# A change to a kernel

A Trainium2 kernel in raw Bass. Each change is traced through the code before it is run; then its result is given, and at the end why.

## The inputs

From the reference program:

~~~python
kernel_name = 'mk_conv_preact_d1_conv_nchw256_r4_8531d2'
_drawn_inputs = setup_inputs
def setup_inputs(seed: int=0):
    np.random.seed(seed)
    _w = jnp.asarray
    def _rec_inputs():
        import jax
        import jax.numpy as jnp
        _gk = jax.random.key(seed)
        x = -0.0003929 + 0.9999 * jax.random.normal(jax.random.fold_in(_gk, 1), (16, 64, 16, 16), jnp.float32)
        return x
    x = _rec_inputs()
    def _L0_conv_setup():
        import jax, jax.numpy as jnp
        import numpy as np
        HEADS = 8
        DIM_HEAD = 16
        key = jax.random.key(seed)
        k1, k2, k3, k4 = jax.random.split(key, 4)
        dim, hidden = (64, HEADS * DIM_HEAD)
        x = jax.random.normal(k1, (16, dim, 16, 16), dtype=jnp.float32)
        w_qkv = jax.random.normal(k2, (hidden * 3, dim), dtype=jnp.float32) * (1.0 / np.sqrt(dim))
        w_out = jax.random.normal(k3, (dim, hidden), dtype=jnp.float32) * (1.0 / np.sqrt(hidden))
        b_out = jax.random.normal(k4, (dim,), dtype=jnp.float32) * 0.01
        return {'x': x, 'w_qkv': w_qkv, 'w_out': w_out, 'b_out': b_out}
    _L0_conv_all = _L0_conv_setup()
    _L0_conv_in = {k: v for k, v in _L0_conv_all.items() if k in ('w_qkv', 'w_out', 'b_out')}
    del _L0_conv_all
    return {'x': x, 'L0_conv_w_qkv': _L0_conv_in['w_qkv'], 'L0_conv_w_out': _L0_conv_in['w_out'], 'L0_conv_b_out': _L0_conv_in['b_out']}
def setup_inputs(seed=0):
    import zlib
    import numpy as np
    out = dict(_drawn_inputs(seed))
    spreads = {}
    factors = {'L0_conv_b_out': 5.426}
    for name, (base, spread) in spreads.items():
        noise = np.random.default_rng([zlib.crc32(name.encode()), seed]).standard_normal(out[name].shape)
        drawn = base * np.exp(spread * noise) if base else spread * noise
        out[name] = jnp.asarray(drawn.astype(out[name].dtype))
    for name, factor in factors.items():
        out[name] = (out[name] * factor).astype(out[name].dtype)
    return out
~~~

## The kernel

This version passes the check below.

~~~python
import concourse.bass as bass
from concourse import mybir
from contextlib import ExitStack
def attention_kernel(nc, x, w_qkv, w_out, b_out, y):
    F32, BF16 = mybir.dt.float32, mybir.dt.bfloat16
    ALU = mybir.AluOpType
    EXP = mybir.ActivationFunctionType.Exp
    X = mybir.AxisListType.X
    BATCH, C, N = x.shape
    HID = w_out.shape[1]
    HEADS, DH = 8, HID // 8
    PAIRS = BATCH // 2
    CH = N // 128
    EPS = 1e-5
    PER_GROUP = 2
    STATS = [[0], [1], [2, 3], [4, 5], [6, 7]]
    GROUPS = [[0, 1, 2], [3, 4, 5], [6, 7]]
    LOADS = [[0], [1], [2, 3], [4, 5], [6, 7]]
    WARM = 9
    group_of = {p: g for g, ps in enumerate(GROUPS) for p in ps}
    load_of = {p: i for i, ps in enumerate(LOADS) for p in ps}
    with ExitStack() as ctx:
        def sb(name, shape, dt=F32):
            return ctx.enter_context(nc.sbuf_tensor(name, shape, dt))
        def bank(name):
            return ctx.enter_context(nc.psum_tensor(name + "_bank", [128, 512], F32))
        def sem(name):
            return ctx.enter_context(nc.semaphore(name))
        ident = sb("ident", [128, 128])
        neg_half = sb("neg_half", [128, 64, 2])
        head_mask = sb("head_mask", [128, HEADS])
        eps_row = sb("eps_row", [128, 2, 2])
        neg_power = sb("neg_power", [128, 2])
        zeros = sb("zeros", [128, 512], BF16)
        scrap = sb("scrap", [128, 1])
        wk = sb("wk", [HID, 2, C])
        wq = sb("wq", [HID, C])
        wv = sb("wv", [HID, 2, C])
        wo = sb("wo", [C, HID])
        bias = sb("bias", [128, 1])
        wkT = sb("wkT", [128, 2, HID])
        woM = sb("woM", [HID, HEADS, C])
        G = sb("G", [128, HEADS, C])
        x_sb = sb("x_sb", [128, PAIRS, N])
        xn = sb("xn", [128, PAIRS, N])
        stats6 = sb("stats6", [128, PAIRS, 6])
        mv = sb("mv", [128, PAIRS, 2])
        gmv = sb("gmv", [128, PAIRS, 2])
        dev = sb("dev", [128, PAIRS])
        var = sb("var", [128, PAIRS])
        rstd = sb("rstd", [128, PAIRS])
        nmax = sb("nmax", [128, BATCH])
        psum_d = sb("psum_d", [128, BATCH])
        rsum = sb("rsum", [128, BATCH])
        P = sb("P", [128, BATCH, N])
        PT = sb("PT", [128, PAIRS, 2, CH, HID])
        xT = sb("xT", [128, PAIRS, CH, 128])
        AT = sb("AT", [128, PAIRS, HID])
        BT = sb("BT", [128, PAIRS, HID])
        B = sb("B", [HID, PAIRS, 2, C])
        MT = sb("MT", [128, PAIRS, 2, C])
        y_sb = sb("y_sb", [128, PAIRS, N])
        k_bank = [bank("k0"), bank("k1")]
        pt_bank = [bank("pt0"), bank("pt1")]
        xt_bank = bank("xt")
        at_bank = bank("at")
        chain_bank = bank("chain")
        y_bank = bank("y")
        y_banks = {p: y_bank for p in range(PAIRS)}
        for i, p in enumerate(GROUPS[-1]):
            y_banks[p] = [k_bank[0], k_bank[1], y_bank][i % 3]
        x_in = [sem(f"x_in{i}") for i in range(len(LOADS))]
        wk_in, wq_in, wv_in, wo_in, bias_in = (sem(n) for n in ("wk_in", "wq_in", "wv_in", "wo_in", "bias_in"))
        zeros_set, ident_set, half_set, mask_set, misc_set, mt_zero, wk_zero = (
            sem(n) for n in ("zeros_set", "ident_set", "half_set", "mask_set", "misc_set", "mt_zero", "wk_zero"))
        wkT_ps, wkT_set, woT_ps, woM_set, g_ps, g_set = (
            sem(n) for n in ("wkT_ps", "wkT_set", "woT_ps", "woM_set", "g_ps", "g_set"))
        bn_done = sem("bn_done")
        mv_done = sem("mv_done")
        gmean_ps = sem("gmean_ps")
        gmv_done = sem("gmv_done")
        dev_done = sem("dev_done")
        var_done = sem("var_done")
        rstd_done = sem("rstd_done")
        xn_done = sem("xn_done")
        k_ps = sem("k_ps")
        max_done = sem("max_done")
        exp_done = sem("exp_done")
        xt_ps = sem("xt_ps")
        xt_done = sem("xt_done")
        pt_ps = sem("pt_ps")
        pt_done = sem("pt_done")
        at_ps = sem("at_ps")
        at_done = sem("at_done")
        bt_ps = sem("bt_ps")
        bt_done = sem("bt_done")
        rsum_done = sem("rsum_done")
        b_ps = sem("b_ps")
        b_done = sem("b_done")
        m_ps = sem("m_ps")
        m_done = [sem("m_done0"), sem("m_done1")]
        y_ps = sem("y_ps")
        y_done = sem("y_done")
        y_out = sem("y_out")
        x_v = x.rearrange("(p two) c n -> (two c) p n", two=2)
        y_v = y.rearrange("(p two) c n -> (two c) p n", two=2)
        block = ctx.enter_context(nc.Block())
        @block.sync
        def _(sp):
            for i, ps in enumerate(LOADS):
                sp.dma_start(x_sb[:, ps[0]:ps[-1] + 1, :], x_v[:, ps[0]:ps[-1] + 1, :]).then_inc(x_in[i], 16)
            for p in range(PAIRS):
                sp.wait_ge(y_done, p + 1)
                sp.dma_start(y_v[:, p, :], y_sb[:, p, :]).then_inc(y_out, 16)
            sp.wait_ge(y_out, 16 * PAIRS)
        @block.gpsimd
        def _(pool):
            def set_const(tile, value, *selects):
                nc.gpsimd.memset(tile, value).then_inc(misc_set, 1)
                steps[0] += 1
                for base, mult, pattern in selects:
                    pool.wait_ge(misc_set, steps[0])
                    last = nc.gpsimd.affine_select(out=tile, in_=tile, compare_op=ALU.is_ge, fill=0.0, base=base,
                                                   pattern=pattern, channel_multiplier=mult)
                    last.then_inc(misc_set, 1)
                    steps[0] += 1
                pool.wait_ge(misc_set, steps[0])
            steps = [0]
            nc.gpsimd.memset(zeros[:, :], 0.0).then_inc(zeros_set, 1)
            nc.gpsimd.memset(wkT[:, :, :], 0.0).then_inc(wk_zero, 1)
            set_const(ident[:, :], 1.0, (0, 1, [[-1, 128]]), (0, -1, [[1, 128]]))
            pool.nop().then_inc(ident_set, 1)
            set_const(neg_half[:, :, :], -1.0 / PER_GROUP, (0, 1, [[-2, 64], [0, 2]]), (1, -1, [[2, 64], [0, 2]]))
            set_const(neg_power[:, :], -0.5)
            set_const(eps_row[:, :, 0], 0.0)
            set_const(eps_row[:, :, 1], -EPS)
            pool.nop().then_inc(half_set, 1)
            set_const(head_mask[:, :], 1.0, (0, 1, [[-DH, HEADS]]), (DH - 1, -1, [[DH, HEADS]]))
            pool.nop().then_inc(mask_set, 1)
            def inverse_std(p):
                pool.wait_ge(var_done, p + 1)
                nc.gpsimd.tensor_tensor(rstd[:, p:p + 1], var[:, p:p + 1], neg_power[:, 0:1],
                                        ALU.pow).then_inc(rstd_done, 1)
            for p in range(PAIRS):
                inverse_std(p)
                if p == 1:
                    nc.gpsimd.memset(MT[:, :, :, :], 0.0).then_inc(mt_zero, 1)
        @block.scalar
        def _(act):
            act.dma_start(wk[:, 0, :], w_qkv[HID:2 * HID, :]).then_inc(wk_in, 16)
            act.dma_start(wk[:, 1, :], w_qkv[HID:2 * HID, :]).then_inc(wk_in, 16)
            act.dma_start(wo[:, :], w_out).then_inc(wo_in, 16)
            act.dma_start(wv[:, 0, :], w_qkv[2 * HID:3 * HID, :]).then_inc(wv_in, 16)
            act.dma_start(wv[:, 1, :], w_qkv[2 * HID:3 * HID, :]).then_inc(wv_in, 16)
            act.dma_start(wq[:, :], w_qkv[0:HID, :]).then_inc(wq_in, 16)
            act.dma_start(bias[0:C, :], b_out).then_inc(bias_in, 16)
            act.dma_start(bias[C:128, :], b_out).then_inc(bias_in, 16)
            act.wait_ge(zeros_set, 1)
            nc.scalar.activation(scrap[:, :], zeros[:, 0:1], EXP)
            act.wait_ge(wkT_ps, 1)
            act.wait_ge(wk_zero, 1)
            for half in range(2):
                rows = slice(C * half, C * half + C)
                nc.scalar.copy(wkT[rows, half, :], pt_bank[0][rows, 0:HID]).then_inc(wkT_set, 1)
            def exps(p):
                act.wait_ge(max_done, p + 1)
                for half in range(2):
                    b = 2 * p + half
                    nc.scalar.activation(P[:, b, :], k_bank[p % 2][:, half * N:(half + 1) * N], EXP,
                                         bias=nmax[:, b:b + 1], accum_out=psum_d[:, b:b + 1]).then_inc(exp_done, 1)
            def copy_pt(p):
                act.wait_ge(pt_ps, p + 1)
                nc.scalar.copy(PT[:, p, :, :, :], pt_bank[p % 2][:, :]).then_inc(pt_done, 1)
            def copy_xt(p):
                act.wait_ge(xt_ps, p + 1)
                nc.scalar.copy(xT[:, p, :, :], xt_bank[:, 0:CH * 128]).then_inc(xt_done, 1)
            def copy_at(g):
                ps = GROUPS[g]
                act.wait_ge(at_ps, ps[-1] + 1)
                nc.scalar.copy(AT[:, ps[0]:ps[-1] + 1, :], at_bank[:, 0:len(ps) * HID]).then_inc(at_done, 1)
            def copy_m(g, half):
                ps = GROUPS[g]
                rows = slice(C * half, C * half + C)
                act.wait_ge(m_ps, g + 1)
                act.wait_ge(mt_zero, 1)
                nc.scalar.copy(MT[rows, ps[0]:ps[-1] + 1, half, :],
                               chain_bank[rows, 0:len(ps) * C]).then_inc(m_done[half], 1)
            for s in range(PAIRS + 3):
                if s < PAIRS:
                    copy_xt(s)
                    exps(s)
                if 0 <= s - 1 < PAIRS:
                    copy_pt(s - 1)
                for g, ps in enumerate(GROUPS):
                    if ps[-1] == s - 2:
                        copy_at(g)
                        copy_m(g, 1)
        @block.vector
        def _(dve):
            def moments(p):
                dve.wait_ge(x_in[load_of[p]], 16)
                nc.vector.bn_stats(stats6[:, p, :], x_sb[:, p, :]).then_inc(bn_done, 1)
                dve.wait_ge(bn_done, p + 1)
                nc.vector.bn_aggr(mv[:, p, :], stats6[:, p, :]).then_inc(mv_done, 1)
            def variances(i):
                ps = STATS[i]
                lo, hi = ps[0], ps[-1] + 1
                dve.wait_ge(gmean_ps, i + 1)
                nc.vector.tensor_tensor(gmv[:, lo:hi, :], at_bank[:, 2 * lo:2 * hi], eps_row[:, 0:hi - lo, :],
                                        ALU.add).then_inc(gmv_done, 1)
                dve.wait_ge(gmv_done, i + 1)
                nc.vector.tensor_tensor(dev[:, lo:hi], mv[:, lo:hi, 0], gmv[:, lo:hi, 0],
                                        ALU.add).then_inc(dev_done, 1)
                dve.wait_ge(dev_done, i + 1)
                for p in ps:
                    nc.vector.scalar_tensor_tensor(var[:, p:p + 1], dev[:, p:p + 1], dev[:, p:p + 1], gmv[:, p, 1:2],
                                                   ALU.mult, ALU.subtract).then_inc(var_done, 1)
            def normalise(p):
                dve.wait_ge(rstd_done, p + 1)
                nc.vector.tensor_scalar(xn[:, p, :], x_sb[:, p, :], gmv[:, p, 0:1], rstd[:, p:p + 1],
                                        ALU.add, ALU.mult).then_inc(xn_done, 1)
            def maxima(p):
                dve.wait_ge(k_ps, p + 1)
                nc.vector.tensor_reduce(nmax[:, 2 * p:2 * p + 2], k_bank[p % 2][:, :].rearrange("d (h n) -> d h n", h=2),
                                        X, ALU.max, negate=True).then_inc(max_done, 1)
            def copy_bt(g):
                ps = GROUPS[g]
                dve.wait_ge(bt_ps, g + 1)
                nc.vector.tensor_copy(BT[:, ps[0]:ps[-1] + 1, :],
                                      chain_bank[:, 0:len(ps) * HID]).then_inc(bt_done, 1)
            def inverse_sums(g):
                lo, hi = 2 * GROUPS[g][0], 2 * GROUPS[g][-1] + 2
                dve.wait_ge(exp_done, hi)
                nc.vector.reciprocal(rsum[:, lo:hi], psum_d[:, lo:hi]).then_inc(rsum_done, 1)
            def scale_b(g):
                ps = GROUPS[g]
                n = 2 * len(ps)
                dve.wait_ge(b_ps, g + 1)
                dve.wait_ge(rsum_done, g + 1)
                nc.vector.tensor_tensor(B[:, ps[0]:ps[-1] + 1, :, :].rearrange("d p h o -> d (p h) o"),
                                        chain_bank[:, 0:n * C].rearrange("d (b o) -> d b o", b=n),
                                        rsum[:, 2 * ps[0]:2 * ps[0] + n].unsqueeze(2).to_broadcast([128, n, C]),
                                        ALU.mult).then_inc(b_done, 1)
            def copy_m(g, half):
                ps = GROUPS[g]
                rows = slice(C * half, C * half + C)
                dve.wait_ge(m_ps, g + 1)
                dve.wait_ge(mt_zero, 1)
                nc.vector.tensor_copy(MT[rows, ps[0]:ps[-1] + 1, half, :],
                                      chain_bank[rows, 0:len(ps) * C]).then_inc(m_done[half], 1)
            def residual(p):
                dve.wait_ge(y_ps, p + 1)
                if p == 0:
                    dve.wait_ge(bias_in, 32)
                nc.vector.scalar_tensor_tensor(y_sb[:, p, :], y_banks[p][:, 0:N], bias[:, :], x_sb[:, p, :],
                                               ALU.add, ALU.add).then_inc(y_done, 1)
            moments(0)
            moments(1)
            variances(0)
            moments(2)
            normalise(0)
            variances(1)
            moments(3)
            dve.wait_ge(woT_ps, 1)
            dve.wait_ge(mask_set, 1)
            nc.vector.tensor_tensor(woM[:, :, :], pt_bank[1][:, 0:C].unsqueeze(1).to_broadcast([128, HEADS, C]),
                                    head_mask[:, :].unsqueeze(2).to_broadcast([128, HEADS, C]),
                                    ALU.mult).then_inc(woM_set, 1)
            normalise(1)
            for s in range(PAIRS + 6):
                if s < PAIRS:
                    maxima(s)
                if s == 0:
                    variances(2)
                if s in (0, 1):
                    moments(4 + 2 * s)
                    moments(5 + 2 * s)
                    normalise(2 + s)
                    variances(3 + s)
                    if s == 0:
                        dve.wait_ge(g_ps, 1)
                        nc.vector.tensor_copy(G[:, :, :], chain_bank[:, :]).then_inc(g_set, 1)
                elif s + 2 < PAIRS:
                    normalise(s + 2)
                for g, ps in enumerate(GROUPS):
                    if ps[-1] == s - 2:
                        copy_bt(g)
                        inverse_sums(g)
                        scale_b(g)
                        copy_m(g, 0)
                        for p in ps:
                            residual(p)
        @block.tensor
        def _(pe):
            def transpose_x(p):
                pe.wait_ge(xn_done, p + 1)
                if p >= 1:
                    pe.wait_ge(xt_done, p)
                for ch in range(CH):
                    last = nc.tensor.transpose(xt_bank[:, ch * 128:(ch + 1) * 128],
                                               xn[:, p, ch * 128:(ch + 1) * 128], ident[:, :])
                last.then_inc(xt_ps, 1)
            def keys(p):
                pe.wait_ge(xn_done, p + 1)
                if p == 0:
                    pe.wait_ge(wkT_set, 2)
                if p >= 2:
                    pe.wait_ge(exp_done, 2 * (p - 1))
                for half in range(2):
                    last = nc.tensor.matmul(k_bank[p % 2][:, half * N:(half + 1) * N], wkT[:, half, :], xn[:, p, :],
                                            start=True, stop=True)
                last.then_inc(k_ps, 1)
            def transpose_p(p):
                pe.wait_ge(exp_done, 2 * p + 2)
                if p == 1:
                    pe.wait_ge(woM_set, 1)
                if p >= 2:
                    pe.wait_ge(pt_done, p - 1)
                for half in range(2):
                    for ch in range(CH):
                        c0 = (half * CH + ch) * 128
                        last = nc.tensor.transpose(pt_bank[p % 2][:, c0:c0 + 128],
                                                   P[:, 2 * p + half, ch * 128:(ch + 1) * 128], ident[:, :])
                last.then_inc(pt_ps, 1)
            def context(p):
                g = group_of[p]
                pe.wait_ge(pt_done, p + 1)
                pe.wait_ge(xt_done, p + 1)
                if p == 0:
                    pe.wait_ge(gmv_done, len(STATS))
                elif p == GROUPS[g][0]:
                    pe.wait_ge(at_done, g)
                c0 = (p - GROUPS[g][0]) * HID
                for ch in range(CH):
                    for half in range(2):
                        rows = slice(C * half, C * half + C)
                        last = nc.tensor.matmul(at_bank[rows, c0:c0 + HID], xT[:, p, ch, rows], PT[:, p, half, ch, :],
                                                start=(ch == 0), stop=(ch == CH - 1))
                last.then_inc(at_ps, 1)
            def heads(g):
                ps = GROUPS[g]
                pe.wait_ge(at_done, g + 1)
                if g == 0:
                    pe.wait_ge(g_set, 1)
                else:
                    for half in range(2):
                        pe.wait_ge(m_done[half], g)
                out = chain_bank[:, 0:len(ps) * HID].rearrange("o (p d) -> o p d", p=len(ps))
                for h in range(HEADS):
                    for half in range(2):
                        rows = slice(C * half, C * half + C)
                        last = nc.tensor.matmul(out[rows, :, h * DH:(h + 1) * DH], G[rows, h, :],
                                                AT[rows, ps[0]:ps[-1] + 1, h * DH:(h + 1) * DH],
                                                start=True, stop=True)
                last.then_inc(bt_ps, 1)
            def transpose_b(g):
                pe.wait_ge(bt_done, g + 1)
                for i, p in enumerate(GROUPS[g]):
                    last = nc.tensor.transpose(chain_bank[:, i * 128:(i + 1) * 128], BT[:, p, :], ident[:, :])
                last.then_inc(b_ps, 1)
            def project(g):
                ps = GROUPS[g]
                pe.wait_ge(b_done, g + 1)
                if g == 0:
                    pe.wait_ge(wq_in, 16)
                for half in range(2):
                    last = nc.tensor.matmul(chain_bank[C * half:C * half + C, 0:len(ps) * C], wq[:, :],
                                            B[:, ps[0]:ps[-1] + 1, half, :], start=True, stop=True)
                last.then_inc(m_ps, 1)
            def outputs(p):
                g = group_of[p]
                for half in range(2):
                    pe.wait_ge(m_done[half], g + 1)
                if y_banks[p] is y_bank:
                    before = [q for q in range(p) if y_banks[q] is y_bank]
                    if before:
                        pe.wait_ge(y_done, before[-1] + 1)
                else:
                    pe.wait_ge(exp_done, BATCH)
                nc.tensor.matmul(y_banks[p][:, 0:N], MT[:, p, :, :], xn[:, p, :],
                                 start=True, stop=True).then_inc(y_ps, 1)
            def group_means(i):
                ps = STATS[i]
                lo, hi = ps[0], ps[-1] + 1
                pe.wait_ge(mv_done, hi)
                if i == 0:
                    pe.wait_ge(half_set, 1)
                else:
                    pe.wait_ge(gmv_done, i)
                nc.tensor.matmul(at_bank[:, 2 * lo:2 * hi], neg_half[:, :, :], mv[:, lo:hi, :],
                                 start=True, stop=True).then_inc(gmean_ps, 1)
            pe.wait_ge(zeros_set, 1)
            for _ in range(WARM):
                nc.tensor.matmul(y_bank[:, :], zeros[:, 0:128], zeros[:, :], start=True, stop=True)
            pe.wait_ge(ident_set, 1)
            pe.wait_ge(wk_in, 32)
            nc.tensor.transpose(pt_bank[0][:, 0:HID], wk[:, :, :], ident[:, :]).then_inc(wkT_ps, 1)
            group_means(0)
            pe.wait_ge(wo_in, 16)
            nc.tensor.transpose(pt_bank[1][:, 0:C], wo[:, :], ident[0:C, 0:C]).then_inc(woT_ps, 1)
            group_means(1)
            for s in range(PAIRS + 4):
                if s < PAIRS:
                    keys(s)
                    transpose_x(s)
                if s < 3:
                    group_means(2 + s)
                if s == 0:
                    pe.wait_ge(woM_set, 1)
                    pe.wait_ge(wv_in, 32)
                    nc.tensor.matmul(chain_bank[:, :], wv[:, :, :], woM[:, :, :], start=True, stop=True).then_inc(g_ps, 1)
                if 0 <= s - 1 < PAIRS:
                    transpose_p(s - 1)
                if 0 <= s - 2 < PAIRS:
                    context(s - 2)
                for g, ps in enumerate(GROUPS):
                    if ps[-1] == s - 2:
                        heads(g)
                        transpose_b(g)
                        project(g)
                        for p in ps:
                            outputs(p)
def kernel(x, L0_conv_w_qkv, L0_conv_w_out, L0_conv_b_out):
    import numpy as np
    import concourse.bacc as bacc
    from concourse.bass_utils import run_bass_kernel_spmd
    nc = bacc.Bacc("TRN2", target_bir_lowering=False, num_devices=1)
    batch, c, h, w = x.shape
    arrays = {
        "x": np.ascontiguousarray(x).reshape(batch, c, h * w),
        "w_qkv": np.ascontiguousarray(L0_conv_w_qkv),
        "w_out": np.ascontiguousarray(L0_conv_w_out),
        "b_out": np.ascontiguousarray(L0_conv_b_out).reshape(c, 1),
    }
    args = [nc.dram_tensor(n, a.shape, mybir.dt.from_np(a.dtype), kind="ExternalInput").ap() for n, a in arrays.items()]
    y = nc.dram_tensor("y", (batch, c, h * w), mybir.dt.float32, kind="ExternalOutput").ap()
    attention_kernel(nc, *args, y)
    r = run_bass_kernel_spmd(nc, [arrays], core_ids=[0])
    return r.results[0]["y"].reshape(batch, c, h, w)
~~~

## The check

Each version is built for the chip and then run in the instruction-level simulator with its race detector on. The run must end, and the outputs must be finite and agree with the reference within bounds. A version can fail by a data race, a semaphore race, a deadlock, NaN or inf, wrong values, a read of memory that it has not written, or a refusal by the build. The simulator fills memory that was never written with NaN and refuses most reads of bytes that still belong to an earlier tile.

## Change 1, to the kernel above

~~~diff
--- before.py
+++ after.py
@@ -14,9 +14,13 @@
     EPS = 1e-5
     PER_GROUP = 2
     STATS = [[0], [1], [2, 3], [4, 5], [6, 7]]
-    GROUPS = [[0, 1, 2], [3, 4, 5], [6, 7]]
-    LOADS = [[0], [1], [2, 3], [4, 5], [6, 7]]
-    WARM = 9
+    GROUPS = [[0, 1, 2, 3], [4, 5, 6, 7]]
+    LOADS = [[0], [1], [2, 3], [4, 5, 6, 7]]
+    WARM = [6, 3, 3]
+    HEADS_STEP = [5, 9]
+    TURN_STEP = [6, 9]
+    MATRIX_STEP = [7, 9]
+    OUT_STEP = [7, 7, 8, 8, 10, 10, 10, 10]
     group_of = {p: g for g, ps in enumerate(GROUPS) for p in ps}
     load_of = {p: i for i, ps in enumerate(LOADS) for p in ps}
     with ExitStack() as ctx:
@@ -27,15 +31,15 @@
         def sem(name):
             return ctx.enter_context(nc.semaphore(name))
         ident = sb("ident", [128, 128])
-        neg_half = sb("neg_half", [128, 64, 2])
+        same_group = sb("same_group", [128, 64, 2])
         head_mask = sb("head_mask", [128, HEADS])
         eps_row = sb("eps_row", [128, 2, 2])
         neg_power = sb("neg_power", [128, 2])
         zeros = sb("zeros", [128, 512], BF16)
         scrap = sb("scrap", [128, 1])
-        wk = sb("wk", [HID, 2, C])
-        wq = sb("wq", [HID, C])
-        wv = sb("wv", [HID, 2, C])
+        w_sb = sb("w_sb", [HID, 3, C])
+        wq, wk, wv = (w_sb[:, i, :] for i in range(3))
+        woT = sb("woT", [HID, C])
         wo = sb("wo", [C, HID])
         bias = sb("bias", [128, 1])
         wkT = sb("wkT", [128, 2, HID])
@@ -70,11 +74,12 @@
         for i, p in enumerate(GROUPS[-1]):
             y_banks[p] = [k_bank[0], k_bank[1], y_bank][i % 3]
         x_in = [sem(f"x_in{i}") for i in range(len(LOADS))]
-        wk_in, wq_in, wv_in, wo_in, bias_in = (sem(n) for n in ("wk_in", "wq_in", "wv_in", "wo_in", "bias_in"))
-        zeros_set, ident_set, half_set, mask_set, misc_set, mt_zero, wk_zero = (
-            sem(n) for n in ("zeros_set", "ident_set", "half_set", "mask_set", "misc_set", "mt_zero", "wk_zero"))
-        wkT_ps, wkT_set, woT_ps, woM_set, g_ps, g_set = (
-            sem(n) for n in ("wkT_ps", "wkT_set", "woT_ps", "woM_set", "g_ps", "g_set"))
+        w_in, wo_in, bias_in = (sem(n) for n in ("w_in", "wo_in", "bias_in"))
+        zeros_set, ident_set, same_set, small_set, mask_set, step_set, mt_zero, wk_zero = (
+            sem(n) for n in ("zeros_set", "ident_set", "same_set", "small_set", "mask_set", "step_set", "mt_zero",
+                             "wk_zero"))
+        wkT_ps, wkT_set, woT_ps, woT_set, woM_set, g_ps, g_set = (
+            sem(n) for n in ("wkT_ps", "wkT_set", "woT_ps", "woT_set", "woM_set", "g_ps", "g_set"))
         bn_done = sem("bn_done")
         mv_done = sem("mv_done")
         gmean_ps = sem("gmean_ps")
@@ -107,61 +112,60 @@
         block = ctx.enter_context(nc.Block())
         @block.sync
         def _(sp):
-            for i, ps in enumerate(LOADS):
-                sp.dma_start(x_sb[:, ps[0]:ps[-1] + 1, :], x_v[:, ps[0]:ps[-1] + 1, :]).then_inc(x_in[i], 16)
+            def load_x(i):
+                lo, hi = LOADS[i][0], LOADS[i][-1] + 1
+                sp.dma_start(x_sb[:, lo:hi, :], x_v[:, lo:hi, :]).then_inc(x_in[i], 16)
+            load_x(0)
+            sp.dma_start(w_sb[:, :, :], w_qkv.rearrange("(t d) c -> d t c", t=3)).then_inc(w_in, 16)
+            load_x(1)
+            load_x(2)
+            sp.dma_start(wo[:, :], w_out).then_inc(wo_in, 16)
+            load_x(3)
+            for half in range(2):
+                sp.dma_start(bias[C * half:C * half + C, :], b_out).then_inc(bias_in, 16)
             for p in range(PAIRS):
                 sp.wait_ge(y_done, p + 1)
                 sp.dma_start(y_v[:, p, :], y_sb[:, p, :]).then_inc(y_out, 16)
             sp.wait_ge(y_out, 16 * PAIRS)
         @block.gpsimd
         def _(pool):
-            def set_const(tile, value, *selects):
-                nc.gpsimd.memset(tile, value).then_inc(misc_set, 1)
-                steps[0] += 1
-                for base, mult, pattern in selects:
-                    pool.wait_ge(misc_set, steps[0])
-                    last = nc.gpsimd.affine_select(out=tile, in_=tile, compare_op=ALU.is_ge, fill=0.0, base=base,
-                                                   pattern=pattern, channel_multiplier=mult)
-                    last.then_inc(misc_set, 1)
-                    steps[0] += 1
-                pool.wait_ge(misc_set, steps[0])
-            steps = [0]
-            nc.gpsimd.memset(zeros[:, :], 0.0).then_inc(zeros_set, 1)
-            nc.gpsimd.memset(wkT[:, :, :], 0.0).then_inc(wk_zero, 1)
-            set_const(ident[:, :], 1.0, (0, 1, [[-1, 128]]), (0, -1, [[1, 128]]))
-            pool.nop().then_inc(ident_set, 1)
-            set_const(neg_half[:, :, :], -1.0 / PER_GROUP, (0, 1, [[-2, 64], [0, 2]]), (1, -1, [[2, 64], [0, 2]]))
-            set_const(neg_power[:, :], -0.5)
-            set_const(eps_row[:, :, 0], 0.0)
-            set_const(eps_row[:, :, 1], -EPS)
-            pool.nop().then_inc(half_set, 1)
-            set_const(head_mask[:, :], 1.0, (0, 1, [[-DH, HEADS]]), (DH - 1, -1, [[DH, HEADS]]))
-            pool.nop().then_inc(mask_set, 1)
+            def keep(tile, op, fill, base, mult, pattern):
+                return nc.gpsimd.affine_select(out=tile, in_=tile, compare_op=op, fill=fill, base=base,
+                                               pattern=pattern, channel_multiplier=mult)
+            nc.gpsimd.memset(ident[:, :], 0.0).then_inc(step_set, 1)
+            pool.wait_ge(step_set, 1)
+            keep(ident[:, :], ALU.not_equal, 1.0, 0, 1, [[-1, 128]]).then_inc(ident_set, 1)
+            nc.gpsimd.memset(head_mask[:, :], 1.0).then_inc(step_set, 1)
+            pool.wait_ge(step_set, 2)
+            keep(head_mask[:, :], ALU.is_ge, 0.0, 0, 1, [[-DH, HEADS]]).then_inc(step_set, 1)
+            pool.wait_ge(step_set, 3)
+            keep(head_mask[:, :], ALU.is_ge, 0.0, DH - 1, -1, [[DH, HEADS]]).then_inc(mask_set, 1)
             def inverse_std(p):
                 pool.wait_ge(var_done, p + 1)
                 nc.gpsimd.tensor_tensor(rstd[:, p:p + 1], var[:, p:p + 1], neg_power[:, 0:1],
                                         ALU.pow).then_inc(rstd_done, 1)
+            pool.wait_ge(small_set, 2)
             for p in range(PAIRS):
                 inverse_std(p)
                 if p == 1:
-                    nc.gpsimd.memset(MT[:, :, :, :], 0.0).then_inc(mt_zero, 1)
+                    pool.wait_ge(woT_set, 1)
+                    pool.wait_ge(mask_set, 1)
+                    nc.gpsimd.tensor_tensor(woM[:, :, :], woT[:, :].unsqueeze(1).to_broadcast([128, HEADS, C]),
+                                            head_mask[:, :].unsqueeze(2).to_broadcast([128, HEADS, C]),
+                                            ALU.mult).then_inc(woM_set, 1)
         @block.scalar
         def _(act):
-            act.dma_start(wk[:, 0, :], w_qkv[HID:2 * HID, :]).then_inc(wk_in, 16)
-            act.dma_start(wk[:, 1, :], w_qkv[HID:2 * HID, :]).then_inc(wk_in, 16)
-            act.dma_start(wo[:, :], w_out).then_inc(wo_in, 16)
-            act.dma_start(wv[:, 0, :], w_qkv[2 * HID:3 * HID, :]).then_inc(wv_in, 16)
-            act.dma_start(wv[:, 1, :], w_qkv[2 * HID:3 * HID, :]).then_inc(wv_in, 16)
-            act.dma_start(wq[:, :], w_qkv[0:HID, :]).then_inc(wq_in, 16)
-            act.dma_start(bias[0:C, :], b_out).then_inc(bias_in, 16)
-            act.dma_start(bias[C:128, :], b_out).then_inc(bias_in, 16)
             act.wait_ge(zeros_set, 1)
             nc.scalar.activation(scrap[:, :], zeros[:, 0:1], EXP)
             act.wait_ge(wkT_ps, 1)
             act.wait_ge(wk_zero, 1)
             for half in range(2):
-                rows = slice(C * half, C * half + C)
-                nc.scalar.copy(wkT[rows, half, :], pt_bank[0][rows, 0:HID]).then_inc(wkT_set, 1)
+                nc.scalar.copy(wkT[C * half:C * half + C, half, :], pt_bank[0][0:C, 0:HID]).then_inc(wkT_set, 1)
+            act.wait_ge(woT_ps, 1)
+            nc.scalar.copy(woT[:, :], pt_bank[1][:, 0:C]).then_inc(woT_set, 1)
+            def copy_g():
+                act.wait_ge(g_ps, 1)
+                nc.scalar.copy(G[:, :, :], chain_bank[:, :]).then_inc(g_set, 1)
             def exps(p):
                 act.wait_ge(max_done, p + 1)
                 for half in range(2):
@@ -174,10 +178,6 @@
             def copy_xt(p):
                 act.wait_ge(xt_ps, p + 1)
                 nc.scalar.copy(xT[:, p, :, :], xt_bank[:, 0:CH * 128]).then_inc(xt_done, 1)
-            def copy_at(g):
-                ps = GROUPS[g]
-                act.wait_ge(at_ps, ps[-1] + 1)
-                nc.scalar.copy(AT[:, ps[0]:ps[-1] + 1, :], at_bank[:, 0:len(ps) * HID]).then_inc(at_done, 1)
             def copy_m(g, half):
                 ps = GROUPS[g]
                 rows = slice(C * half, C * half + C)
@@ -185,15 +185,18 @@
                 act.wait_ge(mt_zero, 1)
                 nc.scalar.copy(MT[rows, ps[0]:ps[-1] + 1, half, :],
                                chain_bank[rows, 0:len(ps) * C]).then_inc(m_done[half], 1)
-            for s in range(PAIRS + 3):
+            copy_xt(0)
+            for s in range(PAIRS + 2):
                 if s < PAIRS:
-                    copy_xt(s)
+                    if s + 1 < PAIRS:
+                        copy_xt(s + 1)
                     exps(s)
+                if s == 0:
+                    copy_g()
                 if 0 <= s - 1 < PAIRS:
                     copy_pt(s - 1)
-                for g, ps in enumerate(GROUPS):
-                    if ps[-1] == s - 2:
-                        copy_at(g)
+                for g in range(len(GROUPS)):
+                    if s == MATRIX_STEP[g]:
                         copy_m(g, 1)
         @block.vector
         def _(dve):
@@ -206,8 +209,8 @@
                 ps = STATS[i]
                 lo, hi = ps[0], ps[-1] + 1
                 dve.wait_ge(gmean_ps, i + 1)
-                nc.vector.tensor_tensor(gmv[:, lo:hi, :], at_bank[:, 2 * lo:2 * hi], eps_row[:, 0:hi - lo, :],
-                                        ALU.add).then_inc(gmv_done, 1)
+                nc.vector.scalar_tensor_tensor(gmv[:, lo:hi, :], at_bank[:, 2 * lo:2 * hi], -1.0 / PER_GROUP,
+                                               eps_row[:, 0:hi - lo, :], ALU.mult, ALU.add).then_inc(gmv_done, 1)
                 dve.wait_ge(gmv_done, i + 1)
                 nc.vector.tensor_tensor(dev[:, lo:hi], mv[:, lo:hi, 0], gmv[:, lo:hi, 0],
                                         ALU.add).then_inc(dev_done, 1)
@@ -223,6 +226,10 @@
                 dve.wait_ge(k_ps, p + 1)
                 nc.vector.tensor_reduce(nmax[:, 2 * p:2 * p + 2], k_bank[p % 2][:, :].rearrange("d (h n) -> d h n", h=2),
                                         X, ALU.max, negate=True).then_inc(max_done, 1)
+            def copy_at(g):
+                ps = GROUPS[g]
+                dve.wait_ge(at_ps, ps[-1] + 1)
+                nc.vector.tensor_copy(AT[:, ps[0]:ps[-1] + 1, :], at_bank[:, 0:len(ps) * HID]).then_inc(at_done, 1)
             def copy_bt(g):
                 ps = GROUPS[g]
                 dve.wait_ge(bt_ps, g + 1)
@@ -254,19 +261,25 @@
                     dve.wait_ge(bias_in, 32)
                 nc.vector.scalar_tensor_tensor(y_sb[:, p, :], y_banks[p][:, 0:N], bias[:, :], x_sb[:, p, :],
                                                ALU.add, ALU.add).then_inc(y_done, 1)
+            nc.vector.memset(zeros[:, :], 0.0).then_inc(zeros_set, 1)
+            nc.vector.memset(wkT[:, :, :], 0.0).then_inc(wk_zero, 1)
+            nc.vector.memset(neg_power[:, :], -0.5).then_inc(small_set, 1)
+            nc.vector.memset(eps_row[:, :, 0], 0.0).then_inc(small_set, 1)
+            nc.vector.memset(eps_row[:, :, 1], -EPS).then_inc(small_set, 1)
+            dve.wait_ge(ident_set, 1)
+            pairs_of_ident = ident[:, :].rearrange("p (g j) -> p g j", j=2)
+            nc.vector.tensor_tensor(same_group[:, :, :], pairs_of_ident[:, :, 0:1].to_broadcast([128, 64, 2]),
+                                    pairs_of_ident[:, :, 1:2].to_broadcast([128, 64, 2]),
+                                    ALU.add).then_inc(same_set, 1)
+            dve.wait_ge(small_set, 3)
             moments(0)
             moments(1)
             variances(0)
+            variances(1)
+            normalise(0)
             moments(2)
-            normalise(0)
-            variances(1)
+            normalise(1)
             moments(3)
-            dve.wait_ge(woT_ps, 1)
-            dve.wait_ge(mask_set, 1)
-            nc.vector.tensor_tensor(woM[:, :, :], pt_bank[1][:, 0:C].unsqueeze(1).to_broadcast([128, HEADS, C]),
-                                    head_mask[:, :].unsqueeze(2).to_broadcast([128, HEADS, C]),
-                                    ALU.mult).then_inc(woM_set, 1)
-            normalise(1)
             for s in range(PAIRS + 6):
                 if s < PAIRS:
                     maxima(s)
@@ -275,21 +288,23 @@
                 if s in (0, 1):
                     moments(4 + 2 * s)
                     moments(5 + 2 * s)
-                    normalise(2 + s)
                     variances(3 + s)
-                    if s == 0:
-                        dve.wait_ge(g_ps, 1)
-                        nc.vector.tensor_copy(G[:, :, :], chain_bank[:, :]).then_inc(g_set, 1)
-                elif s + 2 < PAIRS:
+                if s + 2 < PAIRS:
                     normalise(s + 2)
+                if s == 0:
+                    nc.vector.memset(MT[:, :, :, :], 0.0).then_inc(mt_zero, 1)
                 for g, ps in enumerate(GROUPS):
-                    if ps[-1] == s - 2:
+                    if s == HEADS_STEP[g]:
+                        copy_at(g)
+                    if s == TURN_STEP[g]:
                         copy_bt(g)
                         inverse_sums(g)
+                    if s == MATRIX_STEP[g]:
                         scale_b(g)
                         copy_m(g, 0)
-                        for p in ps:
-                            residual(p)
+                for p in range(PAIRS):
+                    if s == OUT_STEP[p]:
+                        residual(p)
         @block.tensor
         def _(pe):
             def transpose_x(p):
@@ -313,7 +328,7 @@
             def transpose_p(p):
                 pe.wait_ge(exp_done, 2 * p + 2)
                 if p == 1:
-                    pe.wait_ge(woM_set, 1)
+                    pe.wait_ge(woT_set, 1)
                 if p >= 2:
                     pe.wait_ge(pt_done, p - 1)
                 for half in range(2):
@@ -362,9 +377,9 @@
                 ps = GROUPS[g]
                 pe.wait_ge(b_done, g + 1)
                 if g == 0:
-                    pe.wait_ge(wq_in, 16)
-                for half in range(2):
-                    last = nc.tensor.matmul(chain_bank[C * half:C * half + C, 0:len(ps) * C], wq[:, :],
+                    pe.wait_ge(w_in, 16)
+                for half in range(2):
+                    last = nc.tensor.matmul(chain_bank[C * half:C * half + C, 0:len(ps) * C], wq,
                                             B[:, ps[0]:ps[-1] + 1, half, :], start=True, stop=True)
                 last.then_inc(m_ps, 1)
             def outputs(p):
@@ -384,42 +399,60 @@
                 lo, hi = ps[0], ps[-1] + 1
                 pe.wait_ge(mv_done, hi)
                 if i == 0:
-                    pe.wait_ge(half_set, 1)
+                    pe.wait_ge(same_set, 1)
                 else:
                     pe.wait_ge(gmv_done, i)
-                nc.tensor.matmul(at_bank[:, 2 * lo:2 * hi], neg_half[:, :, :], mv[:, lo:hi, :],
+                nc.tensor.matmul(at_bank[:, 2 * lo:2 * hi], same_group[:, :, :], mv[:, lo:hi, :],
                                  start=True, stop=True).then_inc(gmean_ps, 1)
+            def warm(n):
+                for _ in range(n):
+                    nc.tensor.matmul(y_bank[:, :], zeros[:, 0:128], zeros[:, :], start=True, stop=True)
+            def head_weights():
+                pe.wait_ge(woM_set, 1)
+                for half in range(2):
+                    last = nc.tensor.matmul(chain_bank[C * half:C * half + C, :], wv, woM[:, :, :],
+                                            start=True, stop=True)
+                last.then_inc(g_ps, 1)
             pe.wait_ge(zeros_set, 1)
-            for _ in range(WARM):
-                nc.tensor.matmul(y_bank[:, :], zeros[:, 0:128], zeros[:, :], start=True, stop=True)
+            warm(WARM[0])
             pe.wait_ge(ident_set, 1)
-            pe.wait_ge(wk_in, 32)
-            nc.tensor.transpose(pt_bank[0][:, 0:HID], wk[:, :, :], ident[:, :]).then_inc(wkT_ps, 1)
+            pe.wait_ge(w_in, 16)
+            nc.tensor.transpose(pt_bank[0][0:C, 0:HID], wk, ident[:, :]).then_inc(wkT_ps, 1)
             group_means(0)
+            warm(WARM[1])
+            group_means(1)
             pe.wait_ge(wo_in, 16)
             nc.tensor.transpose(pt_bank[1][:, 0:C], wo[:, :], ident[0:C, 0:C]).then_inc(woT_ps, 1)
-            group_means(1)
-            for s in range(PAIRS + 4):
+            warm(WARM[2])
+            transpose_x(0)
+            for s in range(PAIRS + 3):
                 if s < PAIRS:
                     keys(s)
-                    transpose_x(s)
                 if s < 3:
                     group_means(2 + s)
                 if s == 0:
-                    pe.wait_ge(woM_set, 1)
-                    pe.wait_ge(wv_in, 32)
-                    nc.tensor.matmul(chain_bank[:, :], wv[:, :, :], woM[:, :, :], start=True, stop=True).then_inc(g_ps, 1)
+                    head_weights()
+                for g in range(len(GROUPS)):
+                    if s == MATRIX_STEP[g] and s < PAIRS:
+                        project(g)
+                if s + 1 < PAIRS:
+                    transpose_x(s + 1)
+                if 0 <= s - 2 < PAIRS:
+                    context(s - 2)
+                for g in range(len(GROUPS)):
+                    if s == TURN_STEP[g] and s < PAIRS:
+                        transpose_b(g)
                 if 0 <= s - 1 < PAIRS:
                     transpose_p(s - 1)
-                if 0 <= s - 2 < PAIRS:
-                    context(s - 2)
-                for g, ps in enumerate(GROUPS):
-                    if ps[-1] == s - 2:
+                for g in range(len(GROUPS)):
+                    if s == HEADS_STEP[g]:
                         heads(g)
-                        transpose_b(g)
-                        project(g)
-                        for p in ps:
-                            outputs(p)
+                        if s >= PAIRS:
+                            transpose_b(g)
+                            project(g)
+                for p in range(PAIRS):
+                    if s == OUT_STEP[p]:
+                        outputs(p)
 def kernel(x, L0_conv_w_qkv, L0_conv_w_out, L0_conv_b_out):
     import numpy as np
     import concourse.bacc as bacc
~~~

### Trace

1. Hunks in order.
   - Constants: GROUPS becomes two groups of four, LOADS has four entries, WARM is a list, and the step tables are new.
   - Tiles: `same_group` replaces `neg_half`; `w_sb` holds q, k and v; `woT` is new.
   - The lines that build `y_banks` stay as context. Semaphores become `w_in`, `same_set`, `small_set`, `step_set`, `woT_set`.
   - sync: all loads. gpsimd: ident, head_mask, `rstd`, `woM`.
   - scalar: wkT copied from a half-height transpose, woT, G; `copy_xt` one step ahead.
   - vector: memsets, `same_group`, `variances` with a -0.5 scalar, `copy_at`, tables for late steps.
   - tensor: `head_weights`, `warm`, reordered steps.

2. Weights. `w_qkv.rearrange("(t d) c -> d t c", t=3)` fills w_sb[:, 0..2, :] in the order q, k, v, matching `wq, wk, wv`. One DMA increments w_in by 16, and PE waits 16 before `transpose(pt_bank[0][0:C, 0:HID], wk, ...)`. Output is [64,128] from [128,64], which fits. ACT copies partitions 0-63 into rows 0-63 and 64-127 of wkT after `wk_zero`; the starts, 0 and 64, are quadrant starts. `keys(0)` waits wkT_set 2. Closed.

3. Constants. The ident select keeps 0 where p - j is not 0 and fills 1 elsewhere: an identity. `step_set` counts 1, 2, 3 match the waits between Pool instructions. Is `small_set >= 2` enough for neg_power on Pool? It is the first of three increments, all from the DVE, whose queue the Trainium skill calls strict FIFO; two completions include the first. eps_row is read after `small_set, 3`. `same_group` adds the two identity columns of each pair, giving 1 for both members, and `variances` multiplies by -1.0 / PER_GROUP, so the old mean and minus-eps terms return. Closed.

4. woM on Pool. Both operands are SBUF: woT waits `woT_set`, head_mask waits `mask_set`. No PSUM operand reaches GpSimd. Pool blocks here after rstd 0 and 1. ACT needs `woT_ps`, which PE issues after `group_means(1)`, needing only mv_done 2 and gmv_done 1. No cycle. `transpose_p(1)` waits woT_set before overwriting pt_bank[1].

5. First trips for deadlock.
   - PE before the loop ends with `transpose_x(0)`, needing xn_done 1; DVE gives it after `variances(1)`, whose gmean_ps 2 PE issued earlier.
   - PE s=0: keys(0), group_means(2) (mv_done 4, gmv_done 2, both from the DVE prologue), head_weights, transpose_x(1) (xn_done 2, xt_done 1).
   - ACT: copy_xt(0), copy_xt(1), exps(0), copy_g. copy_xt(1) needs xt_ps 2, which nothing in exps(0) holds back.
   - DVE s=0: `variances(3)` waits gmean_ps 4, from PE s=1 after keys(1), which needs xn_done 2 and gmv_done 3, already produced.
   - DVE s=1: `variances(4)` waits gmean_ps 5 at PE s=2, after keys(2) (xn_done 3, exp_done 2). xn_done 3 came from DVE s=0. No cycle.

6. Middle trips.
   - s=5: context(3) raises at_ps to 4, DVE copy_at(0) follows maxima(5) and normalise(7), and PE heads(0) waits at_done 1 and g_set 1. maxima(5) needs keys(5), already issued.
   - s=6: context(4) overwrites at_bank after `at_done, g` with g=1. transpose_b(0) waits bt_done 1 from DVE s=6, after maxima(6).
   - s=7: keys(7) precedes project(0), so DVE reaches scale_b(0); project waits b_done 1. ACT copy_m(0,1) follows copy_pt(6), which needs transpose_p(6), issued before outputs(0).
   - The two copy_m readers use rows 0-63 and 64-127 of chain_bank, different quadrants. Columns: 4 * 128 = 512, exactly one bank. Closed.

7. Last trips. PE `range(PAIRS + 3)` reaches 10; ACT reaches 9, enough for MATRIX_STEP 9; DVE reaches 13. At s=9 PE runs context(7), heads(1) (at_done 2, m_done 1 each), transpose_b(1), project(1), and DVE serves copy_at, copy_bt, inverse_sums, scale_b, copy_m in that order. No deadlock.

8. Output banks. The kept line is `y_banks[p] = [k_bank[0], k_bank[1], y_bank][i % 3]` over GROUPS[-1], now [4, 5, 6, 7]. So p=4 gets k_bank[0], p=5 gets k_bank[1], p=6 gets y_bank, and p=7, with i=3, gets k_bank[0] again. Before the change the group had two pairs, so no bank in it repeated. Does outputs(7) wait for residual(4)?
   - OUT_STEP puts pairs 4 to 7 all at step 10, so PE issues outputs(4), (5), (6), (7) in a row.
   - In `outputs`, only the branch `if y_banks[p] is y_bank` waits on y_done. outputs(6) has before = [0, 1, 2, 3] and waits y_done 4.
   - outputs(7) takes the else branch: `pe.wait_ge(exp_done, BATCH)`, that is 16, plus m_done 2. All were met before outputs(4).
   - residual(4) on DVE reads `y_banks[4][:, 0:N]`, k_bank[0] columns 0-255, after y_ps 5, and raises y_done to 5. No PE wait asks for 5.

9. Can another edge order that read before the write? PE's later waits are y_done 4 (residuals 0 to 3), exp_done 16 and m_done 2; copy_m(1,0) precedes residual(4) in DVE order, so m_done[0] = 2 says nothing of residual(4). The ACT semaphore comes even earlier. Therefore the matmul of pair 7 writes k_bank[0] with no order against the DVE read of the same bytes for pair 4. The Trainium skill's PSUM page calls for a semaphore guard by bank × quadrant between such engines; none exists here. Waits inside residual only order the DVE after PE (y_ps), not the reverse.

10. Remaining: outputs(4) and (5) on the k banks wait exp_done 16, after all maxima and exps have read them. outputs(1) to (3) each wait on the previous y_done. MT is zeroed by DVE before any copy_m through `mt_zero`. Nothing else open.

11. Weighing. Operands appear legal and no wait is circular. The only fault is k_bank[0] reused by pairs 4 and 7 without y_done 5. It is unordered on every schedule, since no wait links them, so the race detector should meet it at step 10. Possible wrong values for pair 4 would be a consequence. The forecast is a data race in PSUM.

Verdict before the run: it fails with a data race (chance of passing: 3 in 100).

### Result

The version failed with a data race.

~~~text
PsumBankConflict: PSUM bank conflict (core 0): DVE READ(k0_bank) and the earlier PE WRITE(k0_bank) both use PSUM bank 0, partitions 0-31, and nothing orders them: the earlier instruction is PE instruction #169 and engine DVE is only synchronized with PE instructions through #166.
Prior Instruction I-613 :  PE Matmult wait:S[exp_done]>=16 out=[dt.float32@k0_bank_set:[[512, 128], [1, 256]]] in=[dt.float32@xn_set+1792:[[2048, 128], [1, 256]], dt.float32@MT_set+896:[[1024, 128], [1, 128]]] start_tensor_calc=True stop_tensor_calc=True tile_size=(128, 128) tile_position=(0, 0)  update:S[y_ps]++1
Current Instruction I-325 : DVE TensorScalarPtr wait:S[y_ps]>=5 out=[dt.float32@y_sb_set+1024:[[2048, 128], [1, 256]]] in=[dt.float32@k0_bank_set:[[512, 128], [1, 256]], dt.float32@bias_set:[[1, 128], [1, 1]], dt.float32@x_sb_set+1024:[[2048, 128], [1, 256]]] op0=AluOpType.add reverse0=False op1=AluOpType.add reverse1=False apply_transpose=False is_tensor_scalar_addr=False is_scalar_tensor_tensor=True is_tensor_tensor_scan=False negate_second_output=False  update:S[y_done]++1
~~~

## Trying a fix

Steps 8 and 9 found this: the PE write with MT_set+896 is outputs(7), the DVE read into y_sb_set+1024 is residual(4), both on k0_bank, under only exp_done 16. The repair tried here makes outputs(7) wait y_done 5, as y_bank's reuse already does.

~~~diff
--- before.py
+++ after.py
@@ -387,9 +387,8 @@
                 for half in range(2):
                     pe.wait_ge(m_done[half], g + 1)
-                if y_banks[p] is y_bank:
-                    before = [q for q in range(p) if y_banks[q] is y_bank]
-                    if before:
-                        pe.wait_ge(y_done, before[-1] + 1)
-                else:
+                before = [q for q in range(p) if y_banks[q] is y_banks[p]]
+                if before:
+                    pe.wait_ge(y_done, before[-1] + 1)
+                if y_banks[p] is not y_bank:
                     pe.wait_ge(exp_done, BATCH)
                 nc.tensor.matmul(y_banks[p][:, 0:N], MT[:, p, :, :], xn[:, p, :],
~~~

outputs(7) now waits y_done 5, reached when residual(4) completes, so the read precedes the overwrite. The counts for y_bank stay as they were. No cycle arises: residual(4) needs y_ps 5, which outputs(4) supplies earlier in PE order, and the residuals before it need only earlier outputs. The remaining risk is a second fault hidden at the last step or wrong values; all other bank reuses appear ordered. Chance of passing: 93 in 100.

The patched version passed the check.

The run confirms that no race, deadlock or wrong value remains in the check; the patched version was not run on a chip. The patch cures the fault, giving up the overlap of pair 7's matmul with `residual(4)`. A free bank for pair 7 in `y_banks` was another place. The try's "under only exp_done 16" is false: `outputs(7)` also waits for both `m_done` counts to reach 2. Its claim that the earlier residuals "need only earlier outputs" leaves out `bias_in` 32, which `residual(0)` also waits for; that count comes from the loads on the sync queue, so no cycle arises from it.

## Why change 1 failed

The deciding rule is the PSUM page of the Trainium skill: guard by bank × quadrant, because hardware does not arbitrate. The same lines stood in the passing kernel, whose last group `[6, 7]` has two pairs, so no bank repeated in it.

On a chip (not run), the `y_done` 4 that `outputs(6)` waits for is already met by step 10, so nothing keeps pair 7's write from falling during or before `residual(4)`: a collision, or pair 7's product read as pair 4's.

The trace in hindsight. Steps 8 and 9 decided it, and both hold on the missing wait.

Step 5 is false in "keys(1), which needs xn_done 2 and gmv_done 3": `keys(1)` waits only `xn_done` 2; `group_means(3)` is what waits `gmv_done` 3, along with `mv_done` 6. The conclusion stands, since all come from earlier DVE work.

Step 9's remark that the ACT semaphore "comes even earlier" rests on no line where `m_done[1]` is meant: ACT and DVE copies are mutually unordered there. The finding does not need it.

No second fault was named. The patched version keeps the step tables and passes, which supports the no-deadlock reading of steps 5 to 7.

To carry over. When a group grows and its members take PSUM banks by `i % n`, list the bank of every member. For each repeat, find the wait that orders the new write after the earlier member's read, looking at the branch actually taken.
